# A change to a kernel

A Trainium2 kernel in raw Bass. Each change is traced through the code before it is run; then its result is given, and at the end why.

## The inputs

From the reference program:

~~~python
kernel_name = 'mk_prb_d2_jaxref_r8_3f9177'
~~~

The reference program's inputs, by name, type and shape:

~~~text
L0_attn_x: float32 [1, 2048, 128]
L0_attn_W_attn: float32 [3072, 128]
L0_attn_b_attn: float32 [3072]
L0_attn_W_proj: float32 [128, 1024]
L0_attn_b_proj: float32 [128]
L0_ffn_weight: float32 [128, 128]
L1_attn_ln1_g: float32 [128]
L1_attn_ln1_b: float32 [128]
L1_attn_Wd: float32 [128, 128]
L1_attn_bd: float32 [128]
L1_attn_Wbc: float32 [32, 128]
L1_attn_bbc: float32 [32]
L1_attn_A_log: float32 [128, 16]
L1_attn_D: float32 [128]
L1_attn_ln2_g: float32 [128]
L1_attn_ln2_b: float32 [128]
L1_attn_W1: float32 [512, 128]
L1_attn_b1: float32 [512]
L1_attn_W2: float32 [128, 512]
L1_attn_b2: float32 [128]
L1_ffn_gate_W: float32 [8, 128]
L1_ffn_w1_e: float32 [8, 128, 512]
L1_ffn_w3_e: float32 [8, 128, 512]
L1_ffn_w2_e: float32 [8, 512, 128]
L1_ffn_w1_s: float32 [8, 128, 64]
L1_ffn_w3_s: float32 [8, 128, 64]
L1_ffn_w2_s: float32 [8, 64, 128]
~~~

## The kernel

This version passes the check below. Parts that the changes do not touch are left out, as marked.

~~~python
from contextlib import ExitStack
import numpy as np
import concourse.bass as bass
from concourse import mybir
F32 = mybir.dt.float32
U16 = mybir.dt.uint16
F16 = mybir.dt.float16
I32 = mybir.dt.int32
ALU = mybir.AluOpType
ACT = mybir.ActivationFunctionType
AX_X = mybir.AxisListType.X
ds = bass.ds
P = 128
T = 2048
C = 128
H = 16
HD = 64
NP = H // 2
NT = T // P
CH = 512
NC4 = T // CH
BUDGET = int(T * 0.2) - 1
BIG = 1e30
EPS = 1e-5
HI_BITS = 15
LO_BITS = 16
BITS = HI_BITS + LO_BITS
PAIR_STEPS = 5
NS = 16
NE = 8
F = 512
def chunks(t):
    n = P * (t + 1)
    return [(c, min(c + CH, n)) for c in range(0, n, CH)]
def units(t):
    n = P * (t + 1)
    return [(c, min(c + 2 * CH, n)) for c in range(0, n, 2 * CH)]
def first_unit(t):
    return sum(H * len(units(u)) for u in range(t))
def first_chunk(t):
    return sum(H * len(chunks(u)) for u in range(t))
def first_mask_chunk(t):
    return sum(len(chunks(u)) for u in range(t))
def mask_steps(t):
    return 2 + 3 * t
def searched(t):
    return P * (t + 1) > BUDGET
def build(nc, A, out):
    with ExitStack() as ctx:
        def sb(name, shape, dt=F32):
            return ctx.enter_context(nc.sbuf_tensor(name, shape, dt))
        def sem(name):
            return ctx.enter_context(nc.semaphore(name))
        wide = ctx.enter_context(nc.psum_tensor("wide", [P, 8 * CH], F32))
        banks = [wide[:, i * CH:(i + 1) * CH] for i in range(8)]
        q_dram = nc.dram_tensor("q_dram", [NP, P, T], F32).ap()
        q0_dram = nc.dram_tensor("q0_dram", [HD, T + 1], F32).ap()
        bc_dram = nc.dram_tensor("bc_dram", [2 * NS, T], F32).ap()
        row_dram = nc.dram_tensor("row_dram", [NT, T], F32).ap()
        keysT = sb("keysT", [P, NP, T])
        values = sb("values", [P, NT, H * HD])
        resT = sb("resT", [P, T])
        wpT = sb("wpT", [P, NP, C])
        ident = sb("ident", [P, P])
        until = sb("until", [P, P])
        ones = sb("ones", [P, P])
        bits = sb("bits", [P, BITS])
        keep3 = sb("keep3", [P, 2 + NT])
        small = sb("small", [P, 256])
        region = sb("region", [P, 15872])
        def part(at, n):
            return region[:, at:at + n]
        waT = part(0, 3 * H * HD)
        xn = part(3072, T).rearrange("p (t c) -> p t c", t=NT)
        xnT = part(5120, T)
        q_stage = [part(7168 + CH * i, CH) for i in range(2)]
        bv_all = part(8192, H * HD)
        wsT = part(9216, C)
        wneg = part(9344, C)
        logit = [part(T * i, T) for i in range(2)]
        penalty = [part(2 * T + T * i, T) for i in range(3)]
        half = part(5 * T, T // 2).bitcast(U16)
        flags = part(5 * T + T // 2, T // 2).bitcast(U16)
        side = part(5 * T, T // 2).bitcast(F16)
        rank = part(5 * T + T // 2, T // 2).bitcast(F16)
        carry = part(5 * T, T)
        at = 6 * T
        probsT = [part(at + CH * i, CH) for i in range(2)]
        y = part(at + 2 * CH, H * HD)
        yT = part(at + 2 * CH + H * HD, H * HD)
        at += 2 * CH + 2 * H * HD
        zq = [part(at + P * i, P) for i in range(2)]
        zf = part(at + 2 * P, P)
        yP = part(at + 3 * P, P)
        stats = small[:, 0:96].rearrange("p (t s) -> p t s", t=NT)
# ... lines 96 to 101 left out
        bias = small[:, 178:180]
# ... lines 103 to 114 left out
        L = sem
# ... lines 116 to 122 left out
        def halves(t):
            both = penalty[t % 3][:, 0:P * (t + 1)].bitcast(U16).rearrange("p (n two) -> p n two", two=2)
            return both[:, :, 0:1].rearrange("p n a -> p (n a)"), both[:, :, 1:2].rearrange("p n a -> p (n a)")
        first_searched = min(t for t in range(NT) if searched(t))
# ... lines 127 to 134 left out
        def evacuated(eng, n):
            if n in by_act:
                eng.wait_ge(s_pa, by_act.index(n) + 1)
            else:
                eng.wait_ge(s_pv_ev, by_dve.index(n) + 1)
# ... lines 140 to 142 left out
        s_ttr = L("s_ttr")
# ... lines 144 to 149 left out
        s_rec = L("s_rec")
        s_y = L("s_y")
        s_zf = L("s_zf")
        s_fqk = L("s_fqk")
        s_relu = L("s_relu")
        s_msk = L("s_msk")
        s_fmm = L("s_fmm")
        s_fcp = L("s_fcp")
        s_big = L("s_big")
        s_row = L("s_row")
        s_carry = L("s_carry")
        s_srch = L("s_srch")
        s_fin = L("s_fin")
        s_half = L("s_half")
        s_low = L("s_low")
        s_side = L("s_side")
        s_dg = L("s_dg")
        s_yt = L("s_yt")
        s_yc = L("s_yc")
        s_pr = L("s_pr")
# ... lines 170 to 173 left out
        def tiles(x):
            return x.rearrange("p (t c) -> p t c", t=NT)
# ... lines 176 to 186 left out
        absz = vv[:, 2 * T:3 * T]
# ... lines 188 to 222 left out
        s_sp = L("s_sp")
# ... lines 224 to 242 left out
        s_out = L("s_out")
        s_ac0 = L("s_ac0")
        s_gm = L("s_gm")
        s_yi = L("s_yi")
        STAT = 2 * NT + 2
        NW = 15
        @block.sync
        def _(sp):
            for dst, src in ((ident[:, :], A["c_ident"]), (until[:, :], A["c_until"]),
                             (ones[:, :], A["c_ones"]),
                             (bits[:, :], A["c_bits"]), (keep3[:, :], A["c_keep"])):
                sp.dma_start(dst, src).then_inc(s_cst, 16)
            sp.dma_start(xn, A["x"].rearrange("(t p) c -> p t c", p=P)).then_inc(s_x, 16)
            sp.dma_start(waT, A["W_attnT"]).then_inc(s_wa, 16)
            sp.dma_start(bqk, A["b_qkT"]).then_inc(s_b, 16)
            sp.dma_start(bp, A["b_proj"]).then_inc(s_b, 16)
            sp.dma_start(bv_all, A["b_v"].to_broadcast([P, H * HD])).then_inc(s_b, 16)
            sp.dma_start(wsT, A["W_signT"]).then_inc(s_wp, 16)
            sp.dma_start(resT[:, :], A["xT"]).then_inc(s_wp, 16)
# ... lines 262 to 267 left out
                n = prods.index(("q", p, c))
                evacuated(sp, n)
                sp.dma_start(q_dram[p, :, c * CH:(c + 1) * CH], q_stage[i % 2]).then_inc(s_qd[i % 2], 16)
                if p == 0:
                    sp.dma_start(q0_dram[:, 1 + c * CH:1 + (c + 1) * CH], q_stage[i % 2][0:HD, :]).then_inc(s_q0[i % 2], 16)
            def load_zf(t):
                if t > 0:
                    sp.wait_ge(s_fqk, first_mask_chunk(t))
                sp.dma_start(zf[0:HD, :], q0_dram[:, t * P:(t + 1) * P]).then_inc(s_zf, 16)
            def load_carry(t):
                n = P * t
                sp.wait_ge(s_big, t)
                sp.dma_start(row_dram[t - 1:t, 0:n], penalty[(t - 1) % 3][P - 1:P, 0:n]).then_inc(s_row, 16)
                sp.wait_ge(s_row, 16 * t)
                if searched(t - 1):
                    sp.wait_ge(s_fin, t - first_searched)
                elif t > 1:
                    sp.wait_ge(s_msk, mask_steps(t - 1))
                sp.dma_start(carry[0:1, 0:n], row_dram[t - 1:t, 0:n]).then_inc(s_carry, 16)
            def load_zq(t, h, par):
                if not (t == 0 and isinstance(h, int) and h < 2):
                    prev = first_unit(t) + len(units(t)) * (h - 1)
                    if isinstance(h, int) and h < 2:
                        prev = first_unit(t) - len(units(t - 1)) * (1 - h)
                    sp.wait_ge(s_qk, prev)
                pair = h // 2 if isinstance(h, int) else (h - par) // 2
                dst = zq[par][HD * par:HD * par + HD, :]
                src = q_dram[ds(pair, 1), HD * par:HD * par + HD, t * P:(t + 1) * P]
                sp.dma_start(dst, src.rearrange("a p n -> (a p) n")).then_inc(s_zq[par], 16)
            sp.wait_ge(s_q0z, 16)
            for i in range(2):
                sp.wait_ge(s_q0[i], 16 * (NC4 // 2))
                sp.wait_ge(s_qd[i], 16 * (NP * NC4 // 2))
            sp.wait_ge(s_stageA, 2)
            sp.wait_ge(s_zpad, 2)
            load_zf(0)
            load_zq(0, 0, 0)
            load_zq(0, 1, 1)
            load_zf(1)
            load_carry(1)
            for t in range(NT):
                if t + 2 < NT:
                    load_zf(t + 2)
                load_zq(t, 2, 0)
                load_zq(t, 3, 1)
                if t + 2 < NT:
                    load_carry(t + 2)
                with sp.Fori(2, NP) as p:
                    load_zq(t, 2 * p, 0)
                    load_zq(t, 2 * p + 1, 1)
                if t + 1 < NT:
                    load_zq(t + 1, 0, 0)
                    load_zq(t + 1, 1, 1)
            sp.wait_ge(s_res, NT)
            sp.wait_ge(s_pvc, first_chunk(NT))
            for dst, src in ((w1m, A["W1T"]), (w2m, A["W2T"].rearrange("(f p) c -> p f c", p=P)), (wd, A["WdT"]),
                             (wbc, A["WbcT"]), (wg, A["gate_WT"]), (b2all, A["b2"].to_broadcast([P, C])),
# ... lines 325 to 328 left out
            def weights(e, par):
                if not (isinstance(e, int) and e < 2):
                    sp.wait_ge(s_eo, NC4 * (e - 1))
                for dst, name in ((w1b[par], "w1"), (w3b[par], "w3")):
                    sp.dma_start(dst, A[name][ds(e, 1), :, :].rearrange("a p f -> (a p) f")).then_inc(s_w[par], 16)
                sp.dma_start(w2b[par], A["w2"][ds(e, 1), :, :].rearrange("a (f p) c -> (a p) f c", p=P)).then_inc(s_w[par], 16)
            def rows(n, j):
                if not (isinstance(n, int) and n < 2):
                    sp.wait_ge(s_bx, n - 1)
                sp.dma_start(rowB[j], bc_dram[ds(n, 1), :].to_broadcast([P, T])).then_inc(s_bb[j], 16)
                if not (isinstance(n, int) and n < 2):
                    sp.wait_ge(s_hc, n - 1)
                sp.dma_start(rowC[j], bc_dram[ds(NS + n, 1), :].to_broadcast([P, T])).then_inc(s_cb[j], 16)
# ... lines 342 to 365 left out
        def _(pool):
            nc.gpsimd.memset(zero, 0.0).then_inc(s_zero, 1)
            pool.wait_ge(s_stageA, 2)
            nc.gpsimd.memset(zq[0], 0.0).then_inc(s_zpad, 1)
            nc.gpsimd.memset(zq[1], 0.0).then_inc(s_zpad, 1)
            def mask(t):
                pen = penalty[t % 3]
                pool.wait_ge(s_relu, first_mask_chunk(t + 1))
                done = mask_steps(t - 1) if t > 0 else 0
                nc.gpsimd.memset(pen[:, 0:1], 0.0).then_inc(s_msk, 1)
                pool.wait_ge(s_msk, done + 1)
                lo = max(0, P * (t - 1))
                w = P * (t + 1) - lo
                nc.gpsimd.affine_select(out=pen[:, lo:lo + w], in_=pen[:, lo:lo + w], compare_op=ALU.is_ge, fill=0.0,
                                        base=P * t - 2 - lo, pattern=[[-1, w]], channel_multiplier=1).then_inc(s_msk, 1)
                if t > 0:
                    pool.wait_ge(s_msk, done + 2)
                    pool.wait_ge(s_carry, 16 * t)
                    nc.gpsimd.tensor_tensor(pen[0:1, 0:P * t], pen[0:1, 0:P * t], carry[0:1, 0:P * t], ALU.add).then_inc(s_msk, 1)
                pool.wait_ge(s_fcp, first_mask_chunk(t + 1))
                dg = pen[:, P * t:P * (t + 1)]
                nc.gpsimd.affine_select(out=dg, in_=dg, compare_op=ALU.is_ge, fill=BIG,
                                        base=0, pattern=[[-1, P]], channel_multiplier=1).then_inc(s_big, 1)
            def exempt(t):
                pool.wait_ge(s_fin, t - first_searched + 1)
                dg = penalty[t % 3][:, P * t:P * (t + 1)]
                nc.gpsimd.affine_select(out=dg, in_=dg, compare_op=ALU.not_equal, fill=0.0,
                                        base=0, pattern=[[-1, P]], channel_multiplier=1).then_inc(s_dg, 1)
            mask(0)
            mask(1)
            for t in range(NT):
                if t + 1 < NT and searched(t + 1):
                    exempt(t + 1)
                if t + 2 < NT:
                    mask(t + 2)
            def inputs(n, j):
                pool.wait_ge(s_bb[j], 16 * (n // 2 + 1) if isinstance(n, int) else 8 * (n - j) + 16)
                if not (isinstance(n, int) and n < 2):
                    pool.wait_ge(s_ya, n - 1)
                nc.gpsimd.tensor_tensor(state[j], dxT, rowB[j], ALU.mult).then_inc(s_bx, 1)
            pool.wait_ge(s_dx, 2)
            for n in range(4):
                inputs(n, n % 2)
            with pool.Fori(1, NE // 2) as p:
                for n in range(4):
                    inputs(4 * p + n, n % 2)
        @block.scalar
        def _(act):
# ... lines 414 to 420 left out
            for n in by_act:
                kind, p, c = prods[n]
                act.wait_ge(s_proj, n + 1)
                if kind == "q":
# ... lines 425 to 428 left out
                    nc.scalar.activation(q_stage[nq % 2], banks[n % 8][:, :], ACT.Identity,
                                         bias=bqn[:, p:p + 1], scale=-0.125).then_inc(s_pa, 1)
                    nq += 1
                else:
                    nc.scalar.activation(keysT[:, p, c * CH:(c + 1) * CH], banks[n % 8][:, :], ACT.Identity,
                                         bias=bqk[:, NP + p:NP + p + 1]).then_inc(s_pa, 1)
            def exps(t, h, par, u):
                a, b = units(t)[u]
                if u == 0:
                    act.wait_ge(s_mb, H * t + h + 1)
                    if t > 0 or not isinstance(h, int) or h >= 2:
                        act.wait_ge(s_rec, H * t + h - 1)
                x = logit[par][:, a:b]
                nc.scalar.activation(x, x, ACT.Exp, bias=bias[:, par:par + 1], scale=-1.0,
                                     accum_out=part_sums[:, 2 * par + u:2 * par + u + 1]).then_inc(s_exp, 1)
            def all_exps(t, h, par):
                for u in range(len(units(t))):
                    exps(t, h, par, u)
            def copy(t, h, c):
                k = len(chunks(t))
                a, b = chunks(t)[c]
                i = first_chunk(t) + k * h + c
                act.wait_ge(s_tr, i + 1)
                if c >= 2 or not (t == 0 and isinstance(h, int) and h == 0):
                    act.wait_ge(s_pvc, i - 1 if c >= 2 else i - c)
                nc.scalar.activation(probsT[c % 2][:, 0:b - a], banks[4 + c % 2][:, 0:b - a], ACT.Copy).then_inc(s_cp, 1)
            def copies(t, h):
                for c in range(len(chunks(t))):
                    copy(t, h, c)
            def outs(t, h, par):
                act.wait_ge(s_pvc, first_chunk(t) + len(chunks(t)) * (h + 1))
                act.wait_ge(s_rec, H * t + h + 1)
                if t > 0:
                    act.wait_ge(s_yt, 2 * t)
                nc.scalar.activation(y[:, ds(h * HD, HD)], banks[6 + par][:, 0:HD], ACT.Copy,
                                     scale=rsum[:, par:par + 1]).then_inc(s_y, 1)
            def sides(t):
                n = P * (t + 1)
                act.wait_ge(s_low, t - first_searched + 1)
                nc.scalar.activation(side[:, 0:n], penalty[t % 3][:, 0:n], ACT.Sign, bias=low, scale=-1.0,
                                     accum_out=balance).then_inc(s_side, 1)
            def mask_relu(t):
                for c, (a, b) in enumerate(chunks(t)):
                    act.wait_ge(s_fqk, first_mask_chunk(t) + c + 1)
                    if c == 0 and t >= 3:
                        act.wait_ge(s_ttr, first_unit(t - 2))
                        act.wait_ge(s_row, 16 * (t - 2))
                        if searched(t - 3):
                            act.wait_ge(s_dg, t - 3 - first_searched + 1)
                    nc.scalar.activation(penalty[t % 3][:, a:b], banks[c][:, 0:b - a], ACT.Relu, scale=-1.0).then_inc(s_relu, 1)
            def mask_copy(t):
                for c, (a, b) in enumerate(chunks(t)):
                    act.wait_ge(s_fmm, first_mask_chunk(t) + c + 1)
                    nc.scalar.activation(penalty[t % 3][:, a:b], banks[c][:, 0:b - a], ACT.Copy).then_inc(s_fcp, 1)
            def upper_halves(t):
                n = P * (t + 1)
                act.wait_ge(s_big, t + 1)
                nc.scalar.activation(half[:, 0:n], halves(t)[1], ACT.Copy).then_inc(s_half, 1)
            for t in range(2):
                mask_relu(t)
                mask_copy(t)
            all_exps(0, 0, 0)
            for t in range(NT):
                def head(h, par, t=t):
                    for c in range(len(chunks(t))):
                        copy(t, h, c)
                        if c % 2 == 1 or c == len(chunks(t)) - 1:
                            exps(t, h + 1, 1 - par, c // 2)
                    outs(t, h, par)
                def two_heads(p):
                    head(2 * p, 0)
                    head(2 * p + 1, 1)
# ... lines 501 to 527 left out
                nc.scalar.activation(yP, banks[4][:, 0:P], ACT.Copy).then_inc(s_yp, 1)
            def from_banks(done, dst, first_bank, **affine):
                for b in range(NC4):
                    act.wait_ge(s_tp, done + b + 1)
                    nc.scalar.activation(dst[:, b * CH:(b + 1) * CH], banks[first_bank + b][:, :],
                                         ACT.Identity if affine else ACT.Copy, **affine).then_inc(s_te, 1)
            def root(n):
                act.wait_ge(s_stat, STAT * n + 2 * NT + 1)
                nc.scalar.activation(sd2, sd2, ACT.Sqrt).then_inc(s_sq, 1)
# ... lines 537 to 543 left out
            nc.scalar.activation(prob, prob, ACT.Exp).then_inc(s_ge, 1)
            nc.scalar.activation(rate, rate, ACT.Exp).then_inc(s_sp, 1)
            for c in range(NC4):
                cols = slice(c * CH, (c + 1) * CH)
                act.wait_ge(s_dl, c + 1)
                nc.scalar.activation(delta[:, cols], banks[c][:, :], ACT.Identity, bias=bd).then_inc(s_z, 1)
            for c in range(NC4):
                cols = slice(c * CH, (c + 1) * CH)
                act.wait_ge(s_dl, NC4 + c + 1)
                nc.scalar.activation(bcT[0:2 * NS, cols], banks[4 + c][0:2 * NS, :], ACT.Identity,
                                     bias=bbc[0:2 * NS, :]).then_inc(s_z, 1)
            act.wait_ge(s_z, NC4)
            nc.scalar.activation(absz, delta, ACT.Abs).then_inc(s_sp, 1)
            act.wait_ge(s_sp, 2)
            nc.scalar.activation(absz, absz, ACT.Exp, scale=-1.0).then_inc(s_sp, 1)
            act.wait_ge(s_sp, 3)
            nc.scalar.activation(absz, absz, ACT.Ln, bias=ones[:, 0:1]).then_inc(s_sp, 1)
            def decays(n, j):
                if not (isinstance(n, int) and n < 2):
                    act.wait_ge(s_sc, n - 1)
                nc.scalar.activation(decay[j], delta, ACT.Exp, scale=rate[:, ds(n, 1)]).then_inc(s_an, 1)
            def silus(e):
                for m in range(4 * NC4):
                    i = 4 * NC4 * e + m
                    act.wait_ge(s_h, i + 1)
                    if not (isinstance(e, int) and e == 0 and m < 2):
                        act.wait_ge(s_gu, i - 1)
                    nc.scalar.activation(silu[m % 2], banks[2 * (m % 2)][:, :], ACT.Silu).then_inc(s_si, 1)
# ... lines 572 to 585 left out
            for i in range(4 * NC4):
                f, c = divmod(i, NC4)
                act.wait_ge(s_ml, i + 1)
                nc.scalar.activation(hidT[:, f, c * CH:(c + 1) * CH], banks[i % 4][:, :], ACT.Gelu,
                                     bias=b1[:, f:f + 1]).then_inc(s_ga, 1)
        @block.tensor
        def _(pe):
            pe.wait_ge(s_cst, 16 * 5)
            for b in range(4):
                for i in range(4):
                    t = 4 * b + i
                    pe.wait_ge(s_xn, t + 1)
                    last = nc.tensor.transpose(banks[b][:, i * P:(i + 1) * P], xn[:, t, :], ident[:, :])
                last.then_inc(s_xt, 1)
            pe.wait_ge(s_wa, 16)
            pe.wait_ge(s_xnT, 4)
            pe.wait_ge(s_ws, 1)
            for n, (kind, p, c) in enumerate(prods):
# ... lines 604 to 612 left out
                else:
                    w, x = wsT, xnT[:, cols]
                nc.tensor.matmul(banks[n % 8][:, :], w, x, start=True, stop=True).then_inc(s_proj, 1)
            pe.wait_ge(s_stageA, 2)
            pe.wait_ge(s_zpad, 2)
            def mask_scores(t):
                pe.wait_ge(s_zf, 16 * (t + 1))
                if t == 1:
                    pe.wait_ge(s_fcp, 1)
                k = len(units(t - 2)) if t > 1 else 0
                for c, (a, b) in enumerate(chunks(t)):
                    if t > 1 and c % 2 == 0:
                        pe.wait_ge(s_ttr, first_unit(t - 2) + k + min(c // 2 + 1, k))
                    nc.tensor.matmul(banks[c][:, 0:b - a], zf[0:HD, :], keysT[0:HD, 0, a:b],
                                     start=True, stop=True).then_inc(s_fqk, 1)
            def mask_sums(t):
                pe.wait_ge(s_msk, mask_steps(t))
                k = len(units(t - 2)) if t > 1 else 0
                for c, (a, b) in enumerate(chunks(t)):
                    if t > 1 and c % 2 == 0:
                        pe.wait_ge(s_ttr, first_unit(t - 2) + 2 * k + min(c // 2 + 1, k))
                    nc.tensor.matmul(banks[c][:, 0:b - a], until[:, :], penalty[t % 3][:, a:b],
                                     start=True, stop=True).then_inc(s_fmm, 1)
            def scores(t, h, par, c):
                a, b = chunks(t)[c]
                k = len(units(t))
                pair = h // 2 if isinstance(h, int) else (h - par) // 2
                if c == 0:
                    pe.wait_ge(s_zq[par], 16 * (NP * t + pair + 1))
                if isinstance(h, int) and h == 0:
                    if t == 0:
                        pe.wait_ge(s_fcp, 2)
                    elif c % 2 == 0:
                        before = len(units(t - 1))
                        pe.wait_ge(s_ttr, first_unit(t) - before + min(c // 2 + 1, before))
                elif isinstance(h, int) and h == 2 and t + 2 < NT:
                    pe.wait_ge(s_relu, first_mask_chunk(t + 2) + c + 1)
                elif isinstance(h, int) and h == 3 and t + 2 < NT:
                    pe.wait_ge(s_fcp, first_mask_chunk(t + 2) + c + 1)
                elif c % 2 == 0:
                    pe.wait_ge(s_ttr, first_unit(t) + k * (h - 1) + c // 2 + 1)
                last = nc.tensor.matmul(banks[c][:, 0:b - a], zq[par], keysT[:, ds(pair, 1), a:b].rearrange("p a n -> p (a n)"),
                                        start=True, stop=True)
                if c % 2 or c == len(chunks(t)) - 1:
                    last.then_inc(s_qk, 1)
            def weigh(t, h, par, ahead=None):
                k = len(chunks(t))
                base = first_chunk(t) + k * h
                def turn(c):
                    a, b = chunks(t)[c]
                    if c == 0 and t > 0:
                        pe.wait_ge(s_yp, t)
                    pe.wait_ge(s_cp, base + c if c == 0 and k % 2 else base + c - 1) if k > 1 or t > 0 or not isinstance(h, int) or h > 0 else None
                    if c % 2 == 0:
                        pe.wait_ge(s_exp, first_unit(t) + len(units(t)) * h + c // 2 + 1)
                    for i in range((b - a) // P):
                        last = nc.tensor.transpose(banks[4 + c % 2][:, i * P:(i + 1) * P],
                                                   logit[par][:, a + i * P:a + (i + 1) * P], ident[:, :])
                    last.then_inc(s_tr, 1)
                def sum_values(c):
                    a, b = chunks(t)[c]
                    pe.wait_ge(s_cp, base + c + 1)
                    if c == 0 and not (t == 0 and isinstance(h, int) and h < 2):
                        pe.wait_ge(s_y, H * t + h - 1)
                    for i in range((b - a) // P):
                        j = a // P + i
                        last = nc.tensor.matmul(banks[6 + par][:, 0:HD], probsT[c % 2][:, i * P:(i + 1) * P],
                                                values[:, j, ds(h * HD, HD)], start=(j == 0), stop=(j == t))
                    last.then_inc(s_pvc, 1)
                k_ahead = len(chunks(ahead[0])) if ahead else 0
                for c in range(k):
# ... lines 684 to 691 left out
            def turn_outputs(t):
                pe.wait_ge(s_y, H * (t + 1))
                pe.wait_ge(s_cp, first_chunk(t + 1))
                for b in range(2):
                    for i in range(4):
                        k = 4 * b + i
                        last = nc.tensor.transpose(banks[4 + b][:, i * P:(i + 1) * P], y[:, k * P:(k + 1) * P], ident[:, :])
                    last.then_inc(s_yt, 1)
            def project(t):
                pe.wait_ge(s_yc, 2 * (t + 1))
                for k in range(NP):
                    last = nc.tensor.matmul(banks[4][:, 0:P], wpT[:, k, :], yT[:, k * P:(k + 1) * P],
                                            start=(k == 0), stop=(k == NP - 1))
                last.then_inc(s_pr, 1)
            for t in range(2):
                mask_scores(t)
# ... lines 708 to 729 left out
            def turn_tiles(src, first_bank):
                for b in range(NC4):
                    for i in range(4):
                        last = nc.tensor.transpose(banks[first_bank + b][:, i * P:(i + 1) * P], src(4 * b + i), ident[:, :])
                    last.then_inc(s_tp, 1)
            pe.wait_ge(s_res, NT)
            turn_tiles(lambda t: resT[:, t * P:(t + 1) * P], 0)
# ... lines 737 to 754 left out
            def hidden(e, par, c):
                x = x1T[:, c * CH:(c + 1) * CH]
                for f in range(4):
                    m = 4 * c + f
                    if not (isinstance(e, int) and e == 0 and m < 2):
                        pe.wait_ge(s_gu, 4 * NC4 * e + m - 1)
                    cols = slice(f * P, (f + 1) * P)
                    nc.tensor.matmul(banks[2 * (m % 2)][:, :], w1b[par][:, cols], x, start=True, stop=True)
                    nc.tensor.matmul(banks[2 * (m % 2) + 1][:, :], w3b[par][:, cols], x, start=True, stop=True).then_inc(s_h, 1)
            def outputs(e, par, c):
                pe.wait_ge(s_gu, 4 * NC4 * e + 4 * (c + 1))
                if not (isinstance(e, int) and e == 0 and c < 2):
                    pe.wait_ge(s_ac, NC4 * e + c - 1)
                for i in range(4):
                    for f in range(4):
                        last = nc.tensor.matmul(banks[4 + c % 2][:, i * P:(i + 1) * P], guT[c % 2][:, f, i * P:(i + 1) * P],
                                                w2b[par][:, f, :], start=(f == 0), stop=(f == 3))
                last.then_inc(s_eo, 1)
            def expert(e, par):
                pe.wait_ge(s_w[par], 48 * (e // 2 + 1) if isinstance(e, int) else 24 * (e - par) + 48)
                for c in range(NC4):
                    hidden(e, par, c)
                    if c > 0:
                        outputs(e, par, c - 1)
                outputs(e, par, NC4 - 1)
# ... lines 780 to 807 left out
        def _(dve):
# ... lines 809 to 841 left out
            for i in range(2):
                dve.wait_ge(s_qd[i], 16 * (NP * NC4 // 2))
            def logits(t, h, par, u):
                k = len(units(t))
                a, b = units(t)[u]
                g = len(chunks(t))
                if not (isinstance(h, int) and h < 2):
                    dve.wait_ge(s_tr, first_chunk(t) + g * (h - 2) + min(2 * u + 2, g))
                elif t > 0:
                    g = len(chunks(t - 1))
                    dve.wait_ge(s_tr, first_chunk(t) - g * (2 - h) + min(2 * u + 2, g))
                dve.wait_ge(s_qk, first_unit(t) + k * h + u + 1)
                nc.vector.tensor_tensor_reduce(logit[par][:, a:b], wide[:, a:b], penalty[t % 3][:, a:b],
                                               1.0, 3e38, ALU.add, ALU.min,
                                               mins[:, 4 * par + u:4 * par + u + 1]).then_inc(s_ttr, 1)
            def least(t, h, par):
                k = len(units(t))
                dve.wait_ge(s_ttr, first_unit(t) + k * (h + 1))
                nc.vector.tensor_reduce(bias[:, par:par + 1], mins[:, 4 * par:4 * par + k], AX_X, ALU.min).then_inc(s_mb, 1)
            def total(t, h, par):
                k = len(units(t))
                dve.wait_ge(s_exp, first_unit(t) + k * (h + 1))
                nc.vector.tensor_reduce(sums[:, par:par + 1], part_sums[:, 2 * par:2 * par + k], AX_X, ALU.add).then_inc(s_sum, 1)
            def recip(t, h, par):
                dve.wait_ge(s_sum, H * t + h + 1)
                if not (t == 0 and isinstance(h, int) and h < 2):
                    dve.wait_ge(s_y, H * t + h - 1)
                nc.vector.reciprocal(rsum[:, par:par + 1], sums[:, par:par + 1]).then_inc(s_rec, 1)
            PER = 3
            AT_FIRST = 1
            AT_HALF = 6
            AT_LAST = 2
            FIN = 5
            STEP_SUM = AT_FIRST + PER * BITS + AT_HALF + AT_LAST + FIN
            def search_base(t):
                return STEP_SUM * sum(searched(u) for u in range(t))
            def keep(t):
                return keep3[:, 0:1] if t == first_searched else keep3[:, 1:2]
            def search_first(t):
                nc.vector.memset(cand, float(1 << (HI_BITS - 1))).then_inc(s_srch, 1)
                dve.wait_ge(s_srch, search_base(t) + AT_FIRST)
                dve.wait_ge(s_half, t - first_searched + 1)
            def step_base(t, i):
                return search_base(t) + AT_FIRST + PER * i + (AT_HALF if i >= HI_BITS else 0)
            def step_count(t, i):
                n = P * (t + 1)
                dve.wait_ge(s_srch, step_base(t, i))
                nc.vector.tensor_scalar(flags[:, 0:n], half[:, 0:n], cand, None, ALU.is_lt, ALU.add, accum_out=count).then_inc(s_srch, 1)
            def step_compare(t, i):
                dve.wait_ge(s_srch, step_base(t, i) + 1)
                nc.vector.tensor_scalar(turn_up, count, keep(t), -0.5, ALU.is_lt, ALU.add).then_inc(s_srch, 1)
            def step_move(t, i):
                dve.wait_ge(s_srch, step_base(t, i) + 2)
                nc.vector.scalar_tensor_tensor(out=cand, in0=turn_up, scalar=bits[:, ds(i, 1)], in1=cand, op0=ALU.mult, op1=ALU.add).then_inc(s_srch, 1)
            def search_half(t):
                n = P * (t + 1)
                at = search_base(t) + AT_FIRST + PER * HI_BITS
                dve.wait_ge(s_srch, at)
                nc.vector.tensor_scalar(upper, cand, -0.5, None, ALU.add).then_inc(s_srch, 1)
                dve.wait_ge(s_srch, at + 1)
                nc.vector.tensor_copy(low.bitcast(U16)[:, 1:2], upper).then_inc(s_srch, 1)
# ... lines 903 to 906 left out
                dve.wait_ge(s_srch, at + 4)
                nc.vector.tensor_tensor(half[:, 0:n], half[:, 0:n], flags[:, 0:n], ALU.max).then_inc(s_srch, 1)
                nc.vector.memset(cand, float(1 << (LO_BITS - 1))).then_inc(s_srch, 1)
                dve.wait_ge(s_srch, at + 6)
            def search_last(t):
                at = search_base(t) + AT_FIRST + PER * BITS + AT_HALF
                dve.wait_ge(s_srch, at)
                nc.vector.tensor_scalar(upper, cand, -0.5, None, ALU.add).then_inc(s_srch, 1)
                dve.wait_ge(s_srch, at + 1)
                nc.vector.tensor_copy(low.bitcast(U16)[:, 0:1], upper).then_inc(s_srch, 1)
                dve.wait_ge(s_srch, at + 2)
                nc.vector.memset(need, 0.0).then_inc(s_low, 1)
            def rank_equals(t):
                n = P * (t + 1)
                at = search_base(t + 1) - FIN
                dve.wait_ge(s_side, t - first_searched + 1)
                nc.vector.tensor_scalar(rank[:, 0:n], side[:, 0:n], 0.0, None, ALU.is_equal).then_inc(s_srch, 1)
                dve.wait_ge(s_srch, at + 1)
                nc.vector.tensor_tensor_scan(rank[:, 0:n], rank[:, 0:n], rank[:, 0:n], 0.0, ALU.add, ALU.max).then_inc(s_srch, 1)
                dve.wait_ge(s_srch, at + 2)
            def prune(t):
                n = P * (t + 1)
                at = search_base(t + 1) - FIN + 2
                nc.vector.tensor_tensor(need, rank[:, n - 1:n], balance, ALU.subtract).then_inc(s_srch, 1)
                dve.wait_ge(s_srch, at + 1)
                nc.vector.tensor_scalar(need, need, 0.5, keep3[:, 2 + t:3 + t], ALU.mult, ALU.add).then_inc(s_srch, 1)
                dve.wait_ge(s_srch, at + 2)
                nc.vector.scalar_tensor_tensor(out=rank[:, 0:n], in0=rank[:, 0:n], scalar=need, in1=side[:, 0:n],
                                               op0=ALU.is_gt, op1=ALU.subtract).then_inc(s_srch, 1)
                dve.wait_ge(s_srch, at + 3)
                pen = penalty[t % 3][:, 0:n]
                if t + 1 < NT:
                    dve.wait_ge(s_row, 16 * (t + 1))
                nc.vector.scalar_tensor_tensor(out=pen, in0=rank[:, 0:n], scalar=BIG, in1=pen, op0=ALU.mult, op1=ALU.max).then_inc(s_fin, 1)
            for t in range(NT):
                ends = t + 1 < NT and searched(t + 1)
                begins = t + 2 < NT and searched(t + 2)
                def slot(h, par, steps=(), t=t):
                    before = (t, h - 2) if h >= 2 else (t - 1, H + h - 2)
                    first, second, third = list(steps) + [None] * (3 - len(steps))
                    if first:
                        step_count(*first)
                    if before[0] >= 0:
                        total(*before, par)
                    if first:
                        step_compare(*first)
                    if before[0] >= 0:
                        recip(*before, par)
                    if first:
                        step_move(*first)
                    logits(t, h, par, 0)
                    if second:
                        step_count(*second)
                        step_compare(*second)
                        step_move(*second)
                    if len(units(t)) > 1:
                        logits(t, h, par, 1)
                    if third:
                        step_count(*third)
                    least(t, h, par)
                    if third:
                        step_compare(*third)
                        step_move(*third)
                dve.wait_ge(s_big, t + 1)
                if searched(t):
                    dve.wait_ge(s_dg, t - first_searched + 1)
                slot(0, 0, [(t + 1, i) for i in range(BITS - 3, BITS)] if ends else ())
                if ends:
                    search_last(t + 1)
                slot(1, 1)
                if t > 0:
                    dve.wait_ge(s_yp, t)
                    cols = slice((t - 1) * P, t * P)
                    nc.vector.tensor_tensor(resT[:, cols], resT[:, cols], yP, ALU.add).then_inc(s_res, 1)
                if ends:
                    rank_equals(t + 1)
                    prune(t + 1)
                slot(2, 0)
                slot(3, 1)
                if begins:
                    search_first(t + 2)
                step = 0
                for h in range(4, H):
                    if h == 10:
                        if begins:
                            search_half(t + 2)
                        slot(h, 0)
# ... lines 994 to 1001 left out
            cols = slice((NT - 1) * P, NT * P)
            nc.vector.tensor_tensor(resT[:, cols], resT[:, cols], yP, ALU.add).then_inc(s_res, 1)
            def layer_norm(n, src, dst):
                at = STAT * n
# ... lines 1006 to 1010 left out
                dve.wait_ge(s_stat, at + 2 * NT)
                nc.vector.tensor_scalar(sd2.rearrange("p (t o) -> p t o", o=1), mv2[:, :, 1:2], EPS, None, ALU.add).then_inc(s_stat, 1)
                dve.wait_ge(s_sq, n + 1)
                nc.vector.reciprocal(rs2, sd2).then_inc(s_stat, 1)
# ... lines 1015 to 1021 left out
            layer_norm(1, lambda t: x1n[:, t, :], lambda t: xaT[:, t * P:(t + 1) * P])
            nc.vector.tensor_tensor(acc, x1, b2all.rearrange("p (o c) -> p o c", o=1).to_broadcast([P, NT, C]), ALU.add).then_inc(s_ac0, 1)
            dve.wait_ge(s_lg, 1)
            gates = [0]
            def gstep(ins):
                gates[0] += 1
                ins.then_inc(s_gt, 1)
                dve.wait_ge(s_gt, gates[0])
            logits8 = banks[4][:, 0:NT * NE].rearrange("p (t e) -> p t e", t=NT)
            gstep(nc.vector.tensor_copy(prob, logits8))
            nc.vector.tensor_reduce(top, prob, AX_X, ALU.max).then_inc(s_gm, 1)
            dve.wait_ge(s_gm, 1)
            gstep(nc.vector.tensor_tensor(prob, prob, top.to_broadcast([P, NT, NE]), ALU.subtract))
# ... lines 1035 to 1046 left out
            gstep(nc.vector.tensor_tensor(gate[:, :, 0:NE], keptw, prob, ALU.mult))
            dve.wait_ge(s_sp, 4)
            nc.vector.scalar_tensor_tensor(out=delta, in0=delta, scalar=0.0, in1=absz, op0=ALU.max, op1=ALU.add).then_inc(s_dx, 1)
            dve.wait_ge(s_dx, 1)
            nc.vector.tensor_tensor(dxT, delta, xsT, ALU.mult).then_inc(s_dx, 1)
            nc.vector.scalar_tensor_tensor(out=ssmT, in0=xsT, scalar=dskip, in1=x1T, op0=ALU.mult, op1=ALU.add).then_inc(s_yi, 1)
            nc.vector.tensor_scalar(rate, rate, -1.0, None, ALU.mult).then_inc(s_dx, 1)
            dve.wait_ge(s_yi, 1)
            def scan(n, j, k):
                if k == 0:
                    dve.wait_ge(s_an, n + 1)
                    dve.wait_ge(s_bx, n + 1)
                    nc.vector.tensor_tensor_scan(state[j], decay[j], state[j], 0.0, ALU.mult, ALU.add).then_inc(s_sc, 1)
                elif k == 1:
                    dve.wait_ge(s_sc, n + 1)
                    dve.wait_ge(s_cb[j], 16 * (n // 2 + 1) if isinstance(n, int) else 8 * (n - j) + 16)
                    nc.vector.tensor_tensor(state[j], state[j], rowC[j], ALU.mult).then_inc(s_hc, 1)
                else:
                    dve.wait_ge(s_hc, n + 1)
                    dve.wait_ge(s_ya, n)
                    nc.vector.tensor_tensor(ssmT, ssmT, state[j], ALU.add).then_inc(s_ya, 1)
            def gated(e, c):
                if not (isinstance(e, int) and e == 0 and c < 2):
                    dve.wait_ge(s_eo, NC4 * e + c - 1)
                for f in range(4):
                    m = 4 * c + f
                    dve.wait_ge(s_si, 4 * NC4 * e + m + 1)
                    nc.vector.tensor_tensor(guT[c % 2][:, f, :], silu[m % 2], banks[2 * (m % 2) + 1][:, :], ALU.mult).then_inc(s_gu, 1)
            def add_up(e, c):
                dve.wait_ge(s_eo, NC4 * e + c + 1)
                if not (isinstance(e, int) and e == 0):
                    dve.wait_ge(s_ac, NC4 * (e - 1) + c + 1)
                for i in range(4):
                    t = 4 * c + i
                    last = nc.vector.scalar_tensor_tensor(
                        out=acc[:, t, :], in0=banks[4 + c % 2][:, i * P:(i + 1) * P],
                        scalar=gate[:, t, ds(e, 1)], in1=acc[:, t, :], op0=ALU.mult, op1=ALU.add)
                last.then_inc(s_ac, 1)
            def expert(e, scans):
                for c in range(NC4):
                    gated(e, c)
                    if c > 0:
                        add_up(e, c - 1)
                    for n, j, k in scans[c]:
                        scan(n, j, k)
                add_up(e, NC4 - 1)
            def steps(n):
                return [[(n, 0, 0), (n, 0, 1)], [(n + 1, 1, 0)], [(n, 0, 2), (n + 1, 1, 1)], [(n + 1, 1, 2)]]
# ... lines 1095 to 1106 left out
            dve.wait_ge(s_ac, NC4 * (NE + 1))
            nc.vector.tensor_tensor(acc, acc, x1n, ALU.add).then_inc(s_ac0, 1)
            dve.wait_ge(s_ac0, 2)
            for c in range(NC4):
                dve.wait_ge(s_m2, c + 1)
                part4 = acc[:, 4 * c:4 * c + 4, :]
                nc.vector.tensor_tensor(part4, part4, banks[4 + c][:, :].rearrange("p (t c) -> p t c", t=4), ALU.add).then_inc(s_o, 1)
def constants():
    bits = np.concatenate([2.0 ** np.arange(n - 1, -1, -1) for n in (HI_BITS, LO_BITS)])
    bits = np.broadcast_to(bits.astype(np.float32), (P, BITS))
    keep = np.full((P, 2 + NT), BUDGET, np.float32)
    t3 = BUDGET // P
    keep[:, 0] = np.minimum(BUDGET, t3 * P + np.arange(P) + 1)
    for t in range(NT):
        keep[:, 2 + t] = keep[:, 0 if t == t3 else 1] - P * (t + 1) / 2
    return {"c_ident": np.eye(P, dtype=np.float32), "c_until": np.triu(np.ones((P, P), np.float32)),
            "c_ones": np.ones((P, P), np.float32), "c_bits": bits, "c_keep": keep}
def layout(x):
    c = np.ascontiguousarray
    g = lambda n: np.asarray(x[n])
    X = g("L0_attn_x")[0]
    a = {"x": X, "xT": X.T, "W_attnT": g("L0_attn_W_attn").T, "b_qkT": g("L0_attn_b_attn")[:2 * H * HD].reshape(-1, P).T,
         "b_v": g("L0_attn_b_attn")[None, 2 * H * HD:], "W_projT": g("L0_attn_W_proj").T, "b_proj": g("L0_attn_b_proj")[:, None],
         "W_signT": g("L0_ffn_weight").T}
    col = lambda n: g(n)[:, None]
    a.update({"W1T": g("L1_attn_W1").T, "W2T": g("L1_attn_W2").T, "WdT": g("L1_attn_Wd").T, "WbcT": g("L1_attn_Wbc").T,
              "gate_WT": g("L1_ffn_gate_W").T, "b2": g("L1_attn_b2")[None], "ln1_g": col("L1_attn_ln1_g"),
              "ln1_b": col("L1_attn_ln1_b"), "bd": col("L1_attn_bd"), "D": col("L1_attn_D"), "ln2_g": col("L1_attn_ln2_g"),
              "ln2_b": col("L1_attn_ln2_b"), "b1T": g("L1_attn_b1").reshape(4, P).T, "bbc": col("L1_attn_bbc"),
              "A_log": g("L1_attn_A_log")})
    ns, d, fs = g("L1_ffn_w1_s").shape
    beside = lambda w: w.transpose(1, 0, 2).reshape(1, d, ns * fs)
    a["w1"] = np.concatenate([g("L1_ffn_w1_e"), beside(g("L1_ffn_w1_s"))])
    a["w3"] = np.concatenate([g("L1_ffn_w3_e"), beside(g("L1_ffn_w3_s"))])
    a["w2"] = np.concatenate([g("L1_ffn_w2_e"), g("L1_ffn_w2_s").reshape(1, ns * fs, d)])
    a.update(constants())
    return {k: c(v) for k, v in a.items()}
def kernel(**inputs):
    import concourse.bacc as bacc
    from concourse.bass_utils import run_bass_kernel_spmd
    arrays = layout(inputs)
    nc = bacc.Bacc("TRN2", target_bir_lowering=False, num_devices=1)
    aps = {n: nc.dram_tensor(n, a.shape, mybir.dt.from_np(a.dtype), kind="ExternalInput").ap() for n, a in arrays.items()}
    out = nc.dram_tensor("out", (1, T, C), F32, kind="ExternalOutput").ap()
    build(nc, aps, out)
    return run_bass_kernel_spmd(nc, [arrays], core_ids=[0]).results[0]["out"]
~~~

## The check

Each version is built for the chip and then run in the instruction-level simulator with its race detector on. The run must end, and the outputs must be finite and agree with the reference within bounds. A version can fail by a data race, a semaphore race, a deadlock, NaN or inf, wrong values, a read of memory that it has not written, or a refusal by the build. The simulator fills memory that was never written with NaN and refuses most reads of bytes that still belong to an earlier tile.

## Change 1, to the kernel above

~~~diff
--- before.py
+++ after.py
@@ -42,7 +42,7 @@
 def first_mask_chunk(t):
     return sum(len(chunks(u)) for u in range(t))
 def mask_steps(t):
-    return 2 + 3 * t
+    return 2 * (t + 1)
 def searched(t):
     return P * (t + 1) > BUDGET
 def build(nc, A, out):
@@ -56,14 +56,13 @@
         q_dram = nc.dram_tensor("q_dram", [NP, P, T], F32).ap()
         q0_dram = nc.dram_tensor("q0_dram", [HD, T + 1], F32).ap()
         bc_dram = nc.dram_tensor("bc_dram", [2 * NS, T], F32).ap()
-        row_dram = nc.dram_tensor("row_dram", [NT, T], F32).ap()
         keysT = sb("keysT", [P, NP, T])
         values = sb("values", [P, NT, H * HD])
         resT = sb("resT", [P, T])
         wpT = sb("wpT", [P, NP, C])
         ident = sb("ident", [P, P])
         until = sb("until", [P, P])
-        ones = sb("ones", [P, P])
+        from_last = sb("from_last", [P, P])
         bits = sb("bits", [P, BITS])
         keep3 = sb("keep3", [P, 2 + NT])
         small = sb("small", [P, 256])
@@ -83,7 +82,6 @@
         flags = part(5 * T + T // 2, T // 2).bitcast(U16)
         side = part(5 * T, T // 2).bitcast(F16)
         rank = part(5 * T + T // 2, T // 2).bitcast(F16)
-        carry = part(5 * T, T)
         at = 6 * T
         probsT = [part(at + CH * i, CH) for i in range(2)]
         y = part(at + 2 * CH, H * HD)
@@ -156,8 +154,6 @@
         s_fmm = L("s_fmm")
         s_fcp = L("s_fcp")
         s_big = L("s_big")
-        s_row = L("s_row")
-        s_carry = L("s_carry")
         s_srch = L("s_srch")
         s_fin = L("s_fin")
         s_half = L("s_half")
@@ -249,7 +245,7 @@
         @block.sync
         def _(sp):
             for dst, src in ((ident[:, :], A["c_ident"]), (until[:, :], A["c_until"]),
-                             (ones[:, :], A["c_ones"]),
+                             (from_last[:, :], A["c_last"]),
                              (bits[:, :], A["c_bits"]), (keep3[:, :], A["c_keep"])):
                 sp.dma_start(dst, src).then_inc(s_cst, 16)
             sp.dma_start(xn, A["x"].rearrange("(t p) c -> p t c", p=P)).then_inc(s_x, 16)
@@ -274,16 +270,6 @@
                 if t > 0:
                     sp.wait_ge(s_fqk, first_mask_chunk(t))
                 sp.dma_start(zf[0:HD, :], q0_dram[:, t * P:(t + 1) * P]).then_inc(s_zf, 16)
-            def load_carry(t):
-                n = P * t
-                sp.wait_ge(s_big, t)
-                sp.dma_start(row_dram[t - 1:t, 0:n], penalty[(t - 1) % 3][P - 1:P, 0:n]).then_inc(s_row, 16)
-                sp.wait_ge(s_row, 16 * t)
-                if searched(t - 1):
-                    sp.wait_ge(s_fin, t - first_searched)
-                elif t > 1:
-                    sp.wait_ge(s_msk, mask_steps(t - 1))
-                sp.dma_start(carry[0:1, 0:n], row_dram[t - 1:t, 0:n]).then_inc(s_carry, 16)
             def load_zq(t, h, par):
                 if not (t == 0 and isinstance(h, int) and h < 2):
                     prev = first_unit(t) + len(units(t)) * (h - 1)
@@ -304,15 +290,10 @@
             load_zq(0, 0, 0)
             load_zq(0, 1, 1)
             load_zf(1)
-            load_carry(1)
             for t in range(NT):
                 if t + 2 < NT:
                     load_zf(t + 2)
-                load_zq(t, 2, 0)
-                load_zq(t, 3, 1)
-                if t + 2 < NT:
-                    load_carry(t + 2)
-                with sp.Fori(2, NP) as p:
+                with sp.Fori(1, NP) as p:
                     load_zq(t, 2 * p, 0)
                     load_zq(t, 2 * p + 1, 1)
                 if t + 1 < NT:
@@ -378,10 +359,6 @@
                 w = P * (t + 1) - lo
                 nc.gpsimd.affine_select(out=pen[:, lo:lo + w], in_=pen[:, lo:lo + w], compare_op=ALU.is_ge, fill=0.0,
                                         base=P * t - 2 - lo, pattern=[[-1, w]], channel_multiplier=1).then_inc(s_msk, 1)
-                if t > 0:
-                    pool.wait_ge(s_msk, done + 2)
-                    pool.wait_ge(s_carry, 16 * t)
-                    nc.gpsimd.tensor_tensor(pen[0:1, 0:P * t], pen[0:1, 0:P * t], carry[0:1, 0:P * t], ALU.add).then_inc(s_msk, 1)
                 pool.wait_ge(s_fcp, first_mask_chunk(t + 1))
                 dg = pen[:, P * t:P * (t + 1)]
                 nc.gpsimd.affine_select(out=dg, in_=dg, compare_op=ALU.is_ge, fill=BIG,
@@ -394,10 +371,10 @@
             mask(0)
             mask(1)
             for t in range(NT):
+                if t + 2 < NT:
+                    mask(t + 2)
                 if t + 1 < NT and searched(t + 1):
                     exempt(t + 1)
-                if t + 2 < NT:
-                    mask(t + 2)
             def inputs(n, j):
                 pool.wait_ge(s_bb[j], 16 * (n // 2 + 1) if isinstance(n, int) else 8 * (n - j) + 16)
                 if not (isinstance(n, int) and n < 2):
@@ -472,7 +449,6 @@
                     act.wait_ge(s_fqk, first_mask_chunk(t) + c + 1)
                     if c == 0 and t >= 3:
                         act.wait_ge(s_ttr, first_unit(t - 2))
-                        act.wait_ge(s_row, 16 * (t - 2))
                         if searched(t - 3):
                             act.wait_ge(s_dg, t - 3 - first_searched + 1)
                     nc.scalar.activation(penalty[t % 3][:, a:b], banks[c][:, 0:b - a], ACT.Relu, scale=-1.0).then_inc(s_relu, 1)
@@ -483,6 +459,8 @@
             def upper_halves(t):
                 n = P * (t + 1)
                 act.wait_ge(s_big, t + 1)
+                if searched(t - 1):
+                    act.wait_ge(s_fin, t - first_searched)
                 nc.scalar.activation(half[:, 0:n], halves(t)[1], ACT.Copy).then_inc(s_half, 1)
             for t in range(2):
                 mask_relu(t)
@@ -557,7 +535,7 @@
             act.wait_ge(s_sp, 2)
             nc.scalar.activation(absz, absz, ACT.Exp, scale=-1.0).then_inc(s_sp, 1)
             act.wait_ge(s_sp, 3)
-            nc.scalar.activation(absz, absz, ACT.Ln, bias=ones[:, 0:1]).then_inc(s_sp, 1)
+            nc.scalar.activation(absz, absz, ACT.Ln, bias=until[:, P - 1:P]).then_inc(s_sp, 1)
             def decays(n, j):
                 if not (isinstance(n, int) and n < 2):
                     act.wait_ge(s_sc, n - 1)
@@ -626,13 +604,28 @@
                     nc.tensor.matmul(banks[c][:, 0:b - a], zf[0:HD, :], keysT[0:HD, 0, a:b],
                                      start=True, stop=True).then_inc(s_fqk, 1)
             def mask_sums(t):
-                pe.wait_ge(s_msk, mask_steps(t))
                 k = len(units(t - 2)) if t > 1 else 0
                 for c, (a, b) in enumerate(chunks(t)):
-                    if t > 1 and c % 2 == 0:
-                        pe.wait_ge(s_ttr, first_unit(t - 2) + 2 * k + min(c // 2 + 1, k))
-                    nc.tensor.matmul(banks[c][:, 0:b - a], until[:, :], penalty[t % 3][:, a:b],
-                                     start=True, stop=True).then_inc(s_fmm, 1)
+                    carried = min(b, P * t)
+                    if carried > a:
+                        if t > 1 and c % 2 == 0:
+                            pe.wait_ge(s_ttr, first_unit(t - 2) + 2 * k + min(c // 2 + 1, k))
+                        pe.wait_ge(s_relu, first_mask_chunk(t) + c + 1)
+                        pe.wait_ge(s_big, t)
+                        nc.tensor.matmul(banks[c][:, 0:carried - a], from_last[:, :], penalty[(t - 1) % 3][:, a:carried],
+                                         start=True, stop=False)
+                pe.wait_ge(s_msk, mask_steps(t))
+                for c, (a, b) in enumerate(chunks(t)):
+                    carried = min(b, P * t)
+                    if carried > a:
+                        last = nc.tensor.matmul(banks[c][:, 0:carried - a], until[:, :], penalty[t % 3][:, a:carried],
+                                                start=False, stop=True)
+                    if b > carried:
+                        if carried <= a and t > 1:
+                            pe.wait_ge(s_ttr, first_unit(t - 2) + 3 * k)
+                        last = nc.tensor.matmul(banks[c][:, max(carried - a, 0):b - a], until[:, :], penalty[t % 3][:, max(a, carried):b],
+                                                start=True, stop=True)
+                    last.then_inc(s_fmm, 1)
             def scores(t, h, par, c):
                 a, b = chunks(t)[c]
                 k = len(units(t))
@@ -936,7 +929,7 @@
                 dve.wait_ge(s_srch, at + 3)
                 pen = penalty[t % 3][:, 0:n]
                 if t + 1 < NT:
-                    dve.wait_ge(s_row, 16 * (t + 1))
+                    dve.wait_ge(s_fmm, first_mask_chunk(t + 2))
                 nc.vector.scalar_tensor_tensor(out=pen, in0=rank[:, 0:n], scalar=BIG, in1=pen, op0=ALU.mult, op1=ALU.max).then_inc(s_fin, 1)
             for t in range(NT):
                 ends = t + 1 < NT and searched(t + 1)
@@ -980,8 +973,9 @@
                     nc.vector.tensor_tensor(resT[:, cols], resT[:, cols], yP, ALU.add).then_inc(s_res, 1)
                 if ends:
                     rank_equals(t + 1)
+                slot(2, 0)
+                if ends:
                     prune(t + 1)
-                slot(2, 0)
                 slot(3, 1)
                 if begins:
                     search_first(t + 2)
@@ -1120,7 +1114,7 @@
     for t in range(NT):
         keep[:, 2 + t] = keep[:, 0 if t == t3 else 1] - P * (t + 1) / 2
     return {"c_ident": np.eye(P, dtype=np.float32), "c_until": np.triu(np.ones((P, P), np.float32)),
-            "c_ones": np.ones((P, P), np.float32), "c_bits": bits, "c_keep": keep}
+            "c_last": np.eye(P, dtype=np.float32)[:, P - 1:] * np.ones((1, P), np.float32), "c_bits": bits, "c_keep": keep}
 def layout(x):
     c = np.ascontiguousarray
     g = lambda n: np.asarray(x[n])
~~~

### Trace

1. The diff in order.
- `mask_steps(t)` becomes `2 * (t + 1)`; semaphore `s_msk`.
- `row_dram`, `carry`, `s_row` and `s_carry` go. SBUF `ones` becomes `from_last`, same shape.
- The fifth constant DMA is now `from_last` from `c_last`; `s_cst`.
- `load_carry` and its calls go; the `zq` loop becomes `Fori(1, NP)`.
- `mask` loses the row-0 add; the Pool loop runs `mask(t + 2)` before `exempt(t + 1)`.
- `mask_relu` loses `s_row`; `upper_halves` gains `s_fin`.
- The Ln bias becomes `until[:, P - 1:P]`.
- `mask_sums` adds a `from_last` matmul over `penalty[(t - 1) % 3]`, banks 0 to 3.
- `prune` waits on `s_fmm` in place of `s_row` and moves after `slot(2, 0)`.
- `constants` supplies `c_last`.

2. `s_msk` count. `mask(t)` now has two increments, memset and affine_select. At t=0 `done`=0 and the sum is 2; at t=1 `done`=2, ending at 4; at t=15 `done`=30, ending at 32 = `mask_steps(15)`. PE waits `mask_steps(t)`. The counts agree.

3. Constants. `np.eye(P)[:, P-1:]` is [128,1], times [1,128] gives [128,128] float32 with ones only in row 127. Five constant DMAs give 80, and PE waits `16 * 5`. Column 127 of `np.triu(ones)` is all ones, so the Ln bias is still 1 on every partition. The printed lines contain no other use of `ones`; some lines are left out.

4. Meaning of the new matmul. Output = stationary transposed times moving, so `from_last` gives `penalty[t-1]` row 127 on every output row. `until` adds the sum over rows up to m. The old code put the same row into row 0 before the triangular sum, so the mathematics is equal. Could the BIG fill spoil it? `s_big >= t` means tile t-1 already holds 1e30 at columns beyond the row index. Row 127 has none, and the other rows contribute 1e30 times 0, a finite zero. Columns read stop at P*t, exactly the written width of tile t-1. No NaN enters.

5. PSUM bits. Middle trip t=5: chunks (0,512), (512,768); `carried` is 512, then 640. Bank 0: start over 512 columns, then `start=False` over the same 512. Bank 1: start over columns 0:128, accumulate over 0:128, then `start=True` on 128:256. That last start clears the bits of the whole bank, but the first group is complete, and the Trainium skill's PSUM page says that bits and not data are cleared. t=4: chunk (512,640) has `carried`=512=a, so one plain matmul over 0:128. t=0: `max(0,0)`=0, plain matmul. t=15: bank 3 carries 1536:1920, then 384:512 starts afresh after the accumulation. No group is cut short.

6. Bank reuse before the early write. The `from_last` matmul in bank c needs the relu read finished and tile t-2's head 2 logits finished. `s_relu >= first_mask_chunk(t) + c + 1` is the first; `s_ttr >= first_unit(t-2) + 2k + min(c//2+1, k)` the second. Even c waits cover the odd bank, as one unit spans two banks. The uncarried chunk, c=1 at t=4, waits `3 * k`, all of head 2; its relu is covered by `s_msk`, since Pool waited for all of `s_relu`. At t=1 the relu wait is 2, and Pool's `s_big` is 1 after `mask(0)`. No collision found.

7. Does anything overwrite `penalty[(t-1) % 3]` while PE reads it? Candidate one is `prune(t-1)`: it waits `s_fmm >= first_mask_chunk(t+1)`, every chunk of tiles up to t. The increment sits on each chunk's last matmul, and the TensorE page says matmuls complete in program order, so `from_last` reads are included. Candidate two is `exempt(t-1)`, behind `s_fin`. Candidate three is `mask_relu(t+2)`: ACT has by then done `mask_copy(t)`, which waited on the same `s_fmm` counts. That covers the removed `s_row` wait too.

8. Is the row copied before pruning? Same line: prune of tile 3 in DVE iteration 2 waits for the sums of tile 4. The carry is the unpruned row, as before.

9. Shared bytes of `half`/`side` and `flags`/`rank`. Formerly `s_big` of tile t+2 implied `s_fin` of tile t+1, because Pool ran exempt first. With the order swapped, `s_big` of tile t+2 no longer implies that `prune(t+1)` has read `side`, which `upper_halves(t+2)` overwrites. The added wait is `s_fin >= (t+2) - 3` = t-1; fins through tile t+1 number t+1-3+1 = t-1. First case: tile 4 waits for 1, tile 3's fin. Tile 3 itself skips, as `searched(2)` is 384 > 408, false. `flags` is written by DVE only after `s_half`. The added line gives this order.

10. Deadlock over the new `prune` wait. DVE iteration t: `slot(0)`, `slot(1)`, `rank_equals`, `slot(2)`, then `prune(t+1)` waits for `mask_sums(t+2)`. That needs `s_ttr` to at most `first_unit(t) + 3k`, which is slot 2 and already issued; `s_big >= t+2`, from `mask(t+1)` in Pool iteration t-1; and `s_msk` from `mask(t+2)`, now ahead of `exempt(t+1)`. Had Pool kept exempt first, a cycle would stand: fin waits fmm, fmm waits msk, msk waits fin. The swap removes it. Could PE or ACT need slot 3 before reaching the sums? `scores(t,3)` waits `s_fcp` of tile t+2, and the logits of slot 3 need `s_qk` from it, so nothing before the sums could depend on those logits in the passing version either; this does not cover the `total` and `recip` ahead of them in slot 3. The exact PE and ACT call places are left out.

11. ACT with the `s_fin` wait. `upper_halves(t+2)` already needed `s_big` of tile t+2, hence `s_fcp` and slot 2. Formerly it needed fin through Pool as well. Fin now needs slot 2 and fmm, both already among its requirements. No new cycle is visible.

12. Next tile. `logits` of tile t+1 wait `s_dg`; exempt(t+1) follows `mask(t+2)` in Pool iteration t, and that mask needs nothing of tile t later than head 2. `mask_relu(t+2)` waits for exempt(t-1), done in Pool iteration t-2. Last trips: iteration 13 prunes tile 14 with `first_mask_chunk(16)`, reached by `mask_sums(15)`; iteration 14 prunes tile 15 without the wait, and Pool skips mask. These finish.

13. `prune` after `slot(2, 0)`: slot 2 has no search steps and touches `sums`, `rsum`, `logit[0]`, `mins` and `penalty[t % 3]`, not `rank`, `side` or `need`. `rank_equals` ended by waiting at+2, and `prune` starts from at+2. The `s_srch` chain is unbroken.

14. SP loop. p=1 gives h=2 and 3, pair 1, prev `first_unit + k*(h-1)`, the same as the static calls. The later `zq` numbering is unchanged, 8 loads per parity per tile.

15. Operands: the new matmuls read fp32 SBUF and write at most 512 fp32 in one bank. SBUF does not grow.

16. Weighing: no fault was found. The riskiest access is the PE read of `penalty[(t-1) % 3]` against `prune`, closed by `dve.wait_ge(s_fmm, first_mask_chunk(t + 2))`; the swapped Pool order is paired with the added `s_fin` wait. Residual risk lies in left-out call places and in small rounding changes near the pruning threshold. The forecast is a pass.

Verdict before the run: it passes the check (chance of passing: 88 in 100).

### Result

The version passed the check.

## Why change 1 passed

A near version failed with a data race:

~~~text
PsumBankConflict: PSUM bank conflict (core 0): Activation READ(wide) and the earlier PE WRITE(wide) both use PSUM bank 0, partitions 0-31, and nothing orders them: the earlier instruction is PE instruction #120 and engine Activation is only synchronized with PE instructions through #119.
Prior Instruction I-4644 :  PE Matmult wait:S[s_big]>=1 out=[dt.float32@wide_set:[[4096, 128], [1, 128]]] in=[dt.float32@region_set+4096:[[15872, 128], [1, 128]], dt.float32@from_last_set:[[128, 128], [1, 128]]] start_tensor_calc=True stop_tensor_calc=False tile_size=(128, 128) tile_position=(0, 0) 
[cut]
~~~

From that version to this one:

~~~diff
--- before.py
+++ after.py
@@ -611,4 +611,5 @@
                         if t > 1 and c % 2 == 0:
                             pe.wait_ge(s_ttr, first_unit(t - 2) + 2 * k + min(c // 2 + 1, k))
+                        pe.wait_ge(s_relu, first_mask_chunk(t) + c + 1)
                         pe.wait_ge(s_big, t)
                         nc.tensor.matmul(banks[c][:, 0:carried - a], from_last[:, :], penalty[(t - 1) % 3][:, a:carried],
~~~

The new `from_last` matmul in `mask_sums(t)` writes `banks[c]`, which `mask_relu(t)` still has to read after `mask_scores(t)`. In the earlier kernel, `pe.wait_ge(s_msk, mask_steps(t))` stood ahead of every sum matmul. Pool raises `s_msk` only after `pool.wait_ge(s_relu, first_mask_chunk(t + 1))`, so that wait covered the relu reads. The change issues the carried matmul before the `s_msk` wait, so this cover is lost for it. `pe.wait_ge(s_relu, first_mask_chunk(t) + c + 1)` restores it per bank.

`pe.wait_ge(s_big, t)` cannot stand in, because it speaks only of tile t-1. At t=1 it asks for 1, which `mask(0)` supplies, while the relu wait asks for 2.

The near version lacks only the `s_relu` line. Its message names PE instruction #120, `wait:S[s_big]>=1`, reading `from_last_set` with `stop_tensor_calc=False`: the carried matmul of t=1 on bank 0. Activation is synchronized only through #119, likely the score matmul that `s_fqk` announces, and the unordered read is likely the Relu of `mask_relu(1)`. The deciding rule comes from the message: two engines on one PSUM bank and the same partitions must be ordered. The PSUM page states the same per bank and quadrant.

On a chip. No chip run of this version is shown, and a pass in the simulator leaves that open.

The trace in hindsight. The forecast was right. Step 6 decided it: it names the relu read of bank c and closes it with `s_relu >= first_mask_chunk(t) + c + 1`, with the correct value 2 at t=1. The near version fails at exactly that place. Step 16 nevertheless ranks the `penalty[(t-1) % 3]` read as riskiest.

Step 1 is false in "The fifth constant DMA is now `from_last`": the order is `ident`, `until`, `from_last`, `bits`, `keep3`, so it is the third of five. The total of 80 is unaffected.

Steps 3, 7, 10 and 11 rested partly on left-out lines: other uses of `ones`, and the PE and ACT call places. The pass settles the open doubts about those call places and about rounding near the pruning threshold, for the simulator and its check.

To carry over. When a matmul is moved or added ahead of an existing semaphore wait, list what that wait covered indirectly, here another engine's read of the same PSUM bank, and find the wait that now orders the early write after that read.
